# A change to a kernel

A Trainium2 kernel in raw Bass. Each change is traced through the code before it is run; then its result is given, and at the end why.

## The inputs

The reference program's inputs, by name, type and shape:

~~~text
x: float32 [32, 64, 512]
ctx_4096: float32 [32, 64, 512]
g_xattn: float32 [1]
g_ffn: float32 [1]
L0_xattn_Wq: float32 [4096, 512]
L0_xattn_Wk: float32 [1024, 512]
L0_xattn_Wv: float32 [1024, 512]
L0_xattn_Wd: float32 [512, 4096]
L0_ffn_qweight: int32 [512, 384]
L0_ffn_weight_scale: float32 [512, 1]
L0_ffn_weight_zero_point: float32 [512, 1]
L0_ffn_bias: float32 [512]
~~~

## The kernel

This version passes the check below. Parts that the changes do not touch are left out, as marked.

~~~python
from contextlib import ExitStack
import concourse.bass as bass
from concourse import mybir
F32 = mybir.dt.float32
F16 = mybir.dt.float16
I32 = mybir.dt.int32
ALU = mybir.AluOpType
ACT = mybir.ActivationFunctionType
AX = mybir.AxisListType
P = 128
B, S, D = 32, 64, 512
HEADS, GROUPS, DK = 32, 8, 128
HPG = HEADS // GROUPS
KC = D // P
TOKENS = B * S
BT = 512
BLOCKS = TOKENS // BT
TILES = BT // P
BPB = BT // S
# ... lines 20 to 26 stand in the diff
Q_SCALE = 2.0 ** -15
K_SCALE = 2.0 ** -20
P_SCALE = 2.0 ** 10
# ... lines 30 to 35 left out
def build(nc, x, ctxT, wqT, wkT, wvT, wdT, g_x, g_f, qw, w_scale, w_zero, bias, out):
    with ExitStack() as stack:
        def sb(name, shape, dt=F32):
            return stack.enter_context(nc.sbuf_tensor(name, shape, dt))
        def bank(name):
            return stack.enter_context(nc.psum_tensor(name, [P, BT], F32))
        def sem(name):
            return stack.enter_context(nc.semaphore(name))
        xacc = sb("xacc", [P, BLOCKS * TILES, D])
        xT = sb("xT", [P, 2, KC, TOKENS], F16)
        cT = sb("cT", [P, 2, KC, TOKENS], F16)
        raw_q = sb("raw_q", [P, HPG, KC, DK])
        raw_k = sb("raw_k", [P, KC, DK])
        raw_v = sb("raw_v", [P, KC, DK])
        raw_d = sb("raw_d", [P, HPG, D])
        wq = sb("wq", [P, 2, HPG, KC, DK], F16)
        wk = sb("wk", [P, 2, KC, DK], F16)
        wv = sb("wv", [P, 2, KC, DK], F16)
        wd = sb("wd", [P, 2, HPG, D], F16)
        q = sb("q", [P, 2, BPB, HPG, S], F16)
        k = sb("k", [P, 2, BT], F16)
        v_nat = sb("v_nat", [P, TILES, 2, DK], F16)
        v_dup = sb("v_dup", [P, 2, BPB, 2, DK], F16)
        sc = sb("sc", [P, PAIRS, BPB, S])
        pr = sb("pr", [P, PAIRS, BPB, 2, S], F16)
        pT = sb("pT", [P, BPB, HPG, S], F16)
        att = sb("att", [P, 2, HPG, BT], F16)
        shared = sb("shared", [P, 4096])
        c_raw = shared[:, :].rearrange("p (s n) -> p s n", s=2)
        ff_raw = shared[:, 0:1536].bitcast(I32).rearrange("p (c n) -> p c n", c=3)
# ... lines 66 to 74 stand in the diff
        row_sum = sb("row_sum", [P, PAIRS, BPB])
        row_inv = sb("row_inv", [P, PAIRS, BPB])
        gates = sb("gates", [P, 2])
        tg = sb("tg", [P, 2])
        tgy = sb("tgy", [P, 1])
        w_max = sb("w_max", [P, 4])
        w_all = sb("w_all", [P, 4])
        w_grd = sb("w_grd", [P, 4])
        w_pow = sb("w_pow", [P, 4])
        w_inv = sb("w_inv", [P, 4])
        w_mul = sb("w_mul", [P, 4])
# ... lines 86 to 94 left out
        c_mul = sb("c_mul", [P, BLOCKS])
        bn = sb("bn", [P, TILES, 6])
        mv = sb("mv", [P, TILES, 2])
# ... lines 98 to 100 left out
        rstd = sb("rstd", [P, TILES])
        x_sum = sb("x_sum", [P, BLOCKS * TILES])
        pa = [bank("pa0"), bank("pa1")]
        py = [bank("py0"), bank("py1")]
# ... lines 105 to 114 stand in the diff
        stored = sem("stored")
        const_0 = sem("const_0")
        const_ok = sem("const_ok")
        tanh_ok = sem("tanh_ok")
        tgy_ok = sem("tgy_ok")
        w_max_ok = sem("w_max_ok")
        w_max_seen = sem("w_max_seen")
        w_red_ok = sem("w_red_ok")
        w_grd_ok = sem("w_grd_ok")
        w_pow_ok = sem("w_pow_ok")
        w_inv_ok = sem("w_inv_ok")
        w_mul_ok = sem("w_mul_ok")
# ... lines 127 to 130 left out
        wk_hi, wk_lo = sem("wk_hi"), sem("wk_lo")
        wv_hi, wv_lo = sem("wv_hi"), sem("wv_lo")
        wd_hi, wd_lo = sem("wd_hi"), sem("wd_lo")
# ... lines 134 to 139 stand in the diff
        xn_ok = sem("xn_ok")
        x_hi, x_lo = sem("x_hi"), sem("x_lo")
        xT_mm = sem("xT_mm")
# ... lines 143 to 155 left out
        pT_mm, pT_ok = sem("pT_mm"), sem("pT_ok")
        av_mm, av_hi, av_lo = sem("av_mm"), sem("av_hi"), sem("av_lo")
        y_mm, y_ok = sem("y_mm"), sem("y_ok")
# ... lines 159 to 165 stand in the diff
        def groups(eng, step):
            for tb in range(BLOCKS):
                step(0, tb, True, False)
            with eng.Fori(1, GROUPS - 1) as g:
                for tb in range(BLOCKS):
                    step(g, tb, False, False)
            for tb in range(BLOCKS):
# ... lines 173 to 178 stand in the diff
        @block.sync
        def _(sp):
            def load_x(tb):
# ... lines 182 to 194 stand in the diff
                sp.wait_ge(v_hi, m + 1)
                sp.wait_ge(v_lo, m + 1)
                for half in range(2):
# ... lines 198 to 205 stand in the diff
            load_ctx(0)
            load_x(1)
            load_ctx(1)
            load_x(2)
            load_x(3)
            duplicate_v(0, 0)
            load_ctx(2)
            def step(g, tb, first, last):
                _, tbm, m = following(g, tb)
                if first and tb == 1:
                    load_ctx(3)
                if not last and tb == 0:
                    sp.wait_ge(wq_hi, 4 * (g + 1))
                    sp.wait_ge(wq_lo, 4 * (g + 1))
                    sp.wait_ge(wk_hi, g + 1)
# ... lines 221 to 233 stand in the diff
                    sp.dma_start(ff_rows[:, BIAS_ROW, :], bias.partition_broadcast(P)).then_inc(ff_ld, 16)
                if last and tb > 1:
                    store(tb - 2)
                if not (last and tb == BLOCKS - 1):
# ... lines 238 to 244 stand in the diff
            store(BLOCKS - 1)
            sp.wait_ge(stored, 16 * BLOCKS * TILES)
        @block.gpsimd
        def _(pool):
# ... lines 249 to 251 left out
            pool.affine_select(out=ident[:, :], in_=ident[:, :], compare_op=ALU.not_equal, fill=1.0, base=0,
                               pattern=[[-1, P]], channel_multiplier=1).then_inc(const_ok, 1)
            for half in range(2):
                pool.wait_ge(const_ok, half + 1)
                rows = mask[half * S:(half + 1) * S, 0, :]
                pool.affine_select(out=rows, in_=rows, compare_op=ALU.is_ge, fill=MASKED, base=0,
                                   pattern=[[-1, S]], channel_multiplier=1).then_inc(const_ok, 1)
            def reduce_ctx(tb):
# ... lines 260 to 281 stand in the diff
                for t in range(tb * TILES, (tb + 1) * TILES):
                    if t == 0:
                        pool.wait_ge(row_ok, 3)
                    pool.wait_ge(xn_ok, BLOCKS * TILES + t + 1)
                    pool.tensor_tensor(xacc[:, t, :], xacc[:, t, :], ff_rows[:, BIAS_ROW, :],
                                       ALU.add).then_inc(xb_ok, 1)
# ... lines 288 to 290 left out
        def _(act):
            def split_ctx(tb):
                act.wait_ge(c_ld[tb], 16)
# ... lines 294 to 306 stand in the diff
            def split_wd(g):
                wait(act, y_mm, 16 * g)
                for h in range(HPG):
                    act.activation(wd[:, HI, h, :], raw_d[:, h, :], ACT.Copy, scale=w_mul[:, 3:4]).then_inc(wd_hi, 1)
            def q_part(m, h):
                act.wait_ge(q_mm, 4 * m + h + 1)
                act.activation(q[:, HI, :, h, :], pa[h % 2][:, :].rearrange("p (b s) -> p b s", b=BPB), ACT.Copy,
                               scale=Q_SCALE).then_inc(q_hi, 1)
            def k_part(m):
                act.wait_ge(k_mm, m + 1)
                act.activation(k[:, HI, :], pa[0][:, :], ACT.Copy, scale=K_SCALE).then_inc(k_hi, 1)
            def v_part(m, par):
                act.wait_ge(v_mm, m + 1)
                wait(act, v_dup_ld[1 - par], 32 * (m + par))
                act.activation(v_nat[:, :, HI, :], pa[1][:, :].rearrange("p (t n) -> p t n", t=TILES), ACT.Copy,
# ... lines 322 to 329 stand in the diff
                at = t % (BLOCKS * TILES) * P
                act.copy(xT[:, :, :, at:at + P],
                         av[t % 2][:, :].bitcast(F16).rearrange("p (c k n) -> p c k n", c=2, k=KC)).then_inc(xT_ok, 1)
# ... lines 333 to 335 left out
            def p_part(n, p):
                act.wait_ge(norm_ok, 2 * n + p + 1)
                act.copy(pr[:, p, :, HI, :], sc[:, p, :, :]).then_inc(p_hi, 1)
            def p_transposed(n, p):
                act.wait_ge(pT_mm, 2 * n + p + 1)
                act.copy(pT[:, :, 2 * p:2 * p + 2, :],
                         pp[:, :].bitcast(F16).rearrange("p (b e s) -> p b e s", b=BPB, e=2)).then_inc(pT_ok, 1)
            def av_part(n, j):
                act.wait_ge(av_mm, 4 * n + j + 1)
                for bb in range(2):
                    at = (2 * j + bb) * S
                    last = act.activation(att[:, HI, :, at:at + S],
# ... lines 348 to 360 stand in the diff
                        split_wq(g, h)
# ... lines 362 to 387 stand in the diff
                ahead = not (last and tb == BLOCKS - 1)
                reweigh = tb == 2 and not last
                ln = (tb + 2) * TILES if first and tb < 2 else (BLOCKS + tb - 1) * TILES if last and tb > 0 else None
                if ahead:
                    q_part(m, 0)
                exp(n, 0)
                if tb == 0:
                    if not first:
                        act.wait_ge(wd_ld, 16 * (g + 1))
                    split_wd(g)
                if ahead:
# ... lines 399 to 409 stand in the diff
                if ahead:
# ... lines 411 to 434 stand in the diff
                dve.wait_ge(red_ok, count)
                dve.tensor_scalar(guarded[:, cols], raw[:, cols], 1e-30, None, ALU.max).then_inc(grd_ok, 1)
                dve.wait_ge(grd_ok, count)
                dve.tensor_scalar(pow2[:, cols].bitcast(I32), guarded[:, cols].bitcast(I32), EXPONENT, None,
                                  ALU.bitwise_and).then_inc(pow_ok, 1)
                dve.wait_ge(pow_ok, count)
                dve.reciprocal(inverse[:, cols], pow2[:, cols]).then_inc(inv_ok_, 1)
                dve.wait_ge(inv_ok_, count)
                dve.tensor_scalar(factor[:, cols], inverse[:, cols], W_SCALE, None, ALU.mult).then_inc(mul_ok, 1)
            def ctx_max(tb):
# ... lines 445 to 464 stand in the diff
                                         raw_d[:, :, :].rearrange("p h n -> p (h n)"))):
                    if i not in which:
                        continue
                    if i == 3:
# ... lines 469 to 481 stand in the diff
                    dve.tensor_copy(w_now[:, :], w_prod[:, :]).then_inc(w_now_ok, 1)
                    dve.wait_ge(w_now_ok, g + 1)
                dve.tensor_scalar(f_score[:, cols], c_pow[:, cols], w_now[:, 0:1], SCORE_UNSCALE,
                                  ALU.mult, ALU.mult).then_inc(f_ok, 1)
                wait(dve, y_ok, 16 * g)
                dve.tensor_scalar(f_y[:, cols], c_pow[:, cols], w_now[:, 1:2], tgy[:, 0:1],
                                  ALU.mult, ALU.mult).then_inc(f_ok, 1)
                dve.wait_ge(f_ok, count)
            def lo_part(out, in0, scale, hi, done):
                dve.scalar_tensor_tensor(out=out, in0=in0, scalar=scale, in1=hi,
                                         op0=ALU.mult, op1=ALU.subtract).then_inc(done, 1)
            def split_wq(g, h):
                dve.wait_ge(wq_hi, 4 * g + h + 1)
                lo_part(wq[:, LO, h, :, :], raw_q[:, h, :, :], w_mul[:, 0:1], wq[:, HI, h, :, :], wq_lo)
# ... lines 496 to 505 left out
            def q_part(m, h):
                dve.wait_ge(q_hi, 4 * m + h + 1)
                lo_part(q[:, LO, :, h, :], pa[h % 2][:, :].rearrange("p (b s) -> p b s", b=BPB), Q_SCALE,
                        q[:, HI, :, h, :], q_lo)
# ... lines 510 to 516 left out
            def scores(n, tb, p):
                dve.wait_ge(s_mm, 2 * n + p + 1)
                dve.scalar_tensor_tensor(out=sc[:, p, :, :], in0=ps[:, :].rearrange("p (b s) -> p b s", b=BPB),
                                         scalar=f_score[:, tb:tb + 1], in1=mask[:, :, :].to_broadcast([P, BPB, S]),
                                         op0=ALU.mult, op1=ALU.add).then_inc(s_masked, 1)
# ... lines 522 to 524 left out
                dve.tensor_tensor(sc[:, p, :, :], sc[:, p, :, :],
                                  row_max[:, p, :].unsqueeze(2).to_broadcast([P, BPB, S]),
                                  ALU.subtract).then_inc(shifted, 1)
            def normalise(n, p):
                dve.wait_ge(exp_ok, 2 * n + p + 1)
                dve.tensor_reduce(row_sum[:, p, :], sc[:, p, :, :], AX.X, ALU.add).then_inc(sum_ok, 1)
# ... lines 531 to 533 left out
                dve.scalar_tensor_tensor(out=sc[:, p, :, :], in0=sc[:, p, :, :], scalar=P_SCALE,
                                         in1=row_inv[:, p, :].unsqueeze(2).to_broadcast([P, BPB, S]),
                                         op0=ALU.mult, op1=ALU.mult).then_inc(norm_ok, 1)
            def p_part(n, p):
                dve.wait_ge(p_hi, 2 * n + p + 1)
                dve.tensor_tensor(pr[:, p, :, LO, :], sc[:, p, :, :], pr[:, p, :, HI, :],
                                  ALU.subtract).then_inc(p_lo, 1)
            def av_part(n, j):
                dve.wait_ge(av_hi, 4 * n + j + 1)
                for bb in range(2):
                    at = (2 * j + bb) * S
                    last = dve.scalar_tensor_tensor(
                        out=att[:, LO, :, at:at + S],
                        in0=av[j % 2][:, bb * 256:(bb + 1) * 256].rearrange("p (h s) -> p h s", h=HPG),
                        scalar=AV_SCALE, in1=att[:, HI, :, at:at + S], op0=ALU.mult, op1=ALU.subtract)
                last.then_inc(av_lo, 1)
            def y_part(n, tb, j):
                dve.wait_ge(y_mm, 4 * n + j + 1)
# ... lines 552 to 565 stand in the diff
                dve.wait_ge(mv_ok, TILES * (call + 1))
                count = 13 * call
                def chained(ins):
                    nonlocal count
                    count += 1
                    ins.then_inc(rs_ok, 1)
                    dve.wait_ge(rs_ok, count)
                chained(dve.tensor_scalar(var_e[:, :], mv[:, :, 1], LN_EPS, None, ALU.add))
                chained(dve.tensor_scalar(rs[:, 4, :].bitcast(I32), var_e[:, :].bitcast(I32), 1, None,
                                          ALU.logical_shift_right))
                chained(dve.tensor_scalar(rs[:, 0, :].bitcast(I32), rs[:, 4, :].bitcast(I32), -1.0, float(RSQRT_MAGIC),
                                          ALU.mult, ALU.add))
                for i in range(3):
                    y = rs[:, i, :]
                    chained(dve.tensor_tensor(rs_t[:, 0, :], y, y, ALU.mult))
                    chained(dve.scalar_tensor_tensor(out=rs_t[:, 1, :], in0=rs_t[:, 0, :], scalar=-0.5, in1=var_e[:, :],
                                                     op0=ALU.mult, op1=ALU.mult))
# ... lines 583 to 596 stand in the diff
                for j, (word, shift) in enumerate(((0, 0), (0, 6), (1, 0), (2, 0))):
                    dve.tensor_scalar(xn[:, j % 2, :].bitcast(I32), ff_raw[:, word, :], shift, 63,
                                      ALU.logical_shift_right, ALU.bitwise_and).then_inc(ffw_int, 1)
                    dve.wait_ge(ffw_int, j + 1)
                    dve.tensor_copy(ff_w[:, j, :], xn[:, j % 2, :].bitcast(I32)).then_inc(ffw_ok, 1)
                dve.tensor_scalar(ff_rows[:, ZERO_ROW, :], ff_rows[:, ZERO_ROW, :], -1.0, None,
                                  ALU.mult).then_inc(row_ok, 1)
                dve.tensor_scalar(ff_rows[:, SCALE_ROW, :], ff_rows[:, SCALE_ROW, :], tg[:, 1:2], 1.0 / XN_SCALE,
# ... lines 605 to 644 stand in the diff
                ahead = not (last and tb == BLOCKS - 1)
                reweigh = tb == 2 and not last
                ln = (tb + 2) * TILES if first and tb < 2 else (BLOCKS + tb - 1) * TILES if last and tb > 0 else None
                if first:
                    if tb == 0:
                        dve.wait_ge(const_ok, 3)
                    unscale(g, slice(tb, tb + 1), 2 * (tb + 1))
                elif tb == 0:
                    unscale(g, slice(0, BLOCKS), 2 * BLOCKS + 2 * g)
                scores(n, tb, 0)
                if ahead:
                    q_part(m, 0)
                scores(n, tb, 1)
# ... lines 658 to 700 stand in the diff
                            split_wq(g + 1, 2 * j)
                            split_wq(g + 1, 2 * j + 1)
# ... lines 703 to 716 stand in the diff
            def product(out, stationary, moving, count):
                for i in range(count):
                    for a, b in PASSES:
                        last = pe.matmul(out, stationary(a, i), moving(b, i),
                                         start=(i == 0 and (a, b) == PASSES[0]),
                                         stop=(i == count - 1 and (a, b) == PASSES[-1]))
                return last
            def q_unit(gm, tbm, m, h, in_first):
                pe.wait_ge(wq_hi, 4 * gm + h + 1)
                pe.wait_ge(wq_lo, 4 * gm + h + 1)
                if h == 0:
                    if in_first:
                        pe.wait_ge(xT_ok, TILES * (tbm + 1))
                    wait(pe, k_hi, m)
                    wait(pe, k_lo, m)
                elif h == 1:
                    wait(pe, v_hi, m)
                    wait(pe, v_lo, m)
# ... lines 735 to 737 left out
                product(pa[h % 2][:, :], lambda a, i: wq[:, a, h, i, :], lambda b, i: xT[:, b, i, toks(tbm)],
                        KC).then_inc(q_mm, 1)
            def k_unit(gm, tbm, m, in_first):
                pe.wait_ge(wk_hi, gm + 1)
# ... lines 742 to 748 stand in the diff
                        KC).then_inc(k_mm, 1)
            def v_unit(gm, tbm, m, tiles):
# ... lines 751 to 755 left out
                for t in tiles:
                    at = tbm * BT + t * P
                    last = product(pa[1][:, t * P:(t + 1) * P], lambda a, i: cT[:, a, i, at:at + P],
                                   lambda b, i: wv[:, b, i, :], KC)
                if TILES - 1 in tiles:
                    last.then_inc(v_mm, 1)
            def score_unit(n, p):
# ... lines 763 to 767 left out
                wait(pe, s_masked, 2 * n + p)
# ... lines 769 to 775 left out
            def p_transpose(n, p):
                pe.wait_ge(p_hi, 2 * n + p + 1)
                pe.wait_ge(p_lo, 2 * n + p + 1)
                wait(pe, pT_ok, 2 * n + p)
# ... lines 780 to 784 left out
            def av_unit(n, par, j):
# ... lines 786 to 788 left out
                wait(pe, av_hi, 4 * n + j - 1)
                wait(pe, av_lo, 4 * n + j - 1)
# ... lines 791 to 797 left out
            def y_unit(g, n, j):
# ... lines 799 to 803 left out
                wait(pe, y_ok, 4 * n + j - 1)
                product(py[j % 2][:, :], lambda a, h: att[:, a, h, j * P:(j + 1) * P],
                        lambda b, h: wd[:, b, h, :], HPG).then_inc(y_mm, 1)
            def ln_transpose(t, av_before):
                pe.wait_ge(x_hi, t + 1)
                pe.wait_ge(x_lo, t + 1)
                wait(pe, xT_ok, t - 1)
                wait(pe, av_hi, av_before)
                wait(pe, av_lo, av_before)
                bank16 = av[t % 2][:, :].bitcast(F16)
# ... lines 814 to 822 stand in the diff
            def ffn_unit(t, y_before):
                if t == 0:
                    pe.wait_ge(ffw_ok, 4)
                pe.wait_ge(xT_ok, BLOCKS * TILES + t + 1)
                if t % TILES < 2:
                    pe.wait_ge(y_ok, y_before)
                wait(pe, f_zero, t - 1)
                for i in range(KC):
                    for a in (HI, LO):
                        last = pe.matmul(py[t % 2][:, :], xT[:, a, i, t * P:(t + 1) * P], ff_w[:, i, :],
                                         start=(i == 0 and a == HI), stop=(i == KC - 1 and a == LO))
# ... lines 834 to 845 left out
            def step(g, tb, first, last):
                n = 4 * g + tb
                gm, tbm, m = following(g, tb)
                ahead = not (last and tb == BLOCKS - 1)
                in_first = first and tbm > 0
                ln = (tb + 2) * TILES if first and tb < 2 else (BLOCKS + tb - 1) * TILES if last and tb > 0 else None
# ... lines 852 to 878 left out
                if ffn:
                    pe.wait_ge(f_zero, (tb - 1) * TILES)
# ... lines 881 to 927 left out
~~~

## The check

Each version is built for the chip and then run in the instruction-level simulator with its race detector on. The run must end, and the outputs must be finite and agree with the reference within bounds. A version can fail by a data race, a semaphore race, a deadlock, NaN or inf, wrong values, a read of memory that it has not written, or a refusal by the build. The simulator fills memory that was never written with NaN and refuses most reads of bytes that still belong to an earlier tile. The race detector takes semaphore waits and drains, with what follows from them, as order. Queue order serves between TensorE's matmuls and transposes, except in the row-tile case below; on another engine it does not order a compute instruction's write after an earlier compute instruction's read, whatever the distance. It also counts as data races, when nothing orders them, two engines on one PSUM bank and 32-partition quadrant, reads included; two matmuls from different row tiles of one tiling mode into one bank and quadrant; and two Pool instructions in which different Q7 cores both read or both write the same 16 partitions, the cores being counted from each operand's start partition. A wait on an engine's compute instruction covers its earlier compute instructions. Most reads of SBUF or PSUM bytes last written under another tensor's name are refused, padding included.

## Change 1, to the kernel above

~~~diff
--- before.py
+++ after.py
@@ -20,7 +20,8 @@
 PAIRS = HPG // 2
 HI, LO = 0, 1
 PASSES = ((HI, HI), (HI, LO), (LO, HI))
-UNITS = 10
+SLOTS = 3
+FFN_POOL_TILES = 2 * TILES
 LN_EPS = 1e-5
 XN_SCALE = 2.0 ** 8
 W_SCALE = 2.0 ** 12
@@ -66,9 +67,9 @@
         ff_w = shared[:, 1536:2560].bitcast(F16).rearrange("p (j n) -> p j n", j=4)
         ff_rows = shared[:, 2560:4096].rearrange("p (r n) -> p r n", r=3)
         ZERO_ROW, SCALE_ROW, BIAS_ROW = range(3)
-        xn = sb("xn", [P, 2, D])
-        xs = sb("xs", [P, 2, D])
-        xh = sb("xh", [P, 2, 2, D], F16)
+        xn = sb("xn", [P, SLOTS, D])
+        xh = sb("xh", [P, SLOTS, 2, D], F16)
+        xs = [raw_k[:, :, :].rearrange("p k n -> p (k n)"), raw_v[:, :, :].rearrange("p k n -> p (k n)")]
         ident = sb("ident", [P, P], F16)
         mask = sb("mask", [P, 1, S])
         row_max = sb("row_max", [P, PAIRS, BPB])
@@ -105,10 +106,12 @@
         av = [bank("av0"), bank("av1")]
         ps = bank("ps")
         pp = bank("pp")
+        x0_ld = [sem(f"x0_ld{i}") for i in range(TILES)]
         x_ld = [sem(f"x_ld{i}") for i in range(BLOCKS)]
         c_ld = [sem(f"c_ld{i}") for i in range(BLOCKS)]
         g_ld = sem("g_ld")
-        wqkv_ld = sem("wqkv_ld")
+        wq_ld = sem("wq_ld")
+        wkv_ld = sem("wkv_ld")
         wd_ld = sem("wd_ld")
         ff_ld = sem("ff_ld")
         v_dup_ld = [sem("v_dup_ld0"), sem("v_dup_ld1")]
@@ -134,6 +137,7 @@
         c_max_ok, c_red_ok, c_grd_ok, c_pow_ok, c_inv_ok, c_mul_ok = [
             sem(s) for s in ("c_max_ok", "c_red_ok", "c_grd_ok", "c_pow_ok", "c_inv_ok", "c_mul_ok")]
         c_hi, c_lo = sem("c_hi"), sem("c_lo")
+        c_scaled = sem("c_scaled")
         bn_ok = sem("bn_ok")
         mv_ok = sem("mv_ok")
         rs_ok = sem("rs_ok")
@@ -159,7 +163,8 @@
         ffw_int, ffw_ok = sem("ffw_int"), sem("ffw_ok")
         row_ok = sem("row_ok")
         f_mm = sem("f_mm")
-        f_zero, f_scaled, xb_ok, f_out = sem("f_zero"), sem("f_scaled"), sem("xb_ok"), sem("f_out")
+        f_zero, f_scaled, xb_ok = sem("f_zero"), sem("f_scaled"), sem("xb_ok")
+        out_pool, out_dve = sem("out_pool"), sem("out_dve")
         def wait(eng, s, count):
             if not isinstance(count, int) or count > 0:
                 eng.wait_ge(s, count)
@@ -173,6 +178,8 @@
                 step(GROUPS - 1, tb, False, True)
         def following(g, tb):
             return (g, tb + 1, 4 * g + tb + 1) if tb + 1 < BLOCKS else (g + 1, 0, 4 * g + BLOCKS)
+        def scales(g):
+            return g + 2
         def toks(tb):
             return slice(tb * BT, (tb + 1) * BT)
         block = stack.enter_context(nc.Block())
@@ -182,13 +189,14 @@
                 sp.dma_start(xacc[:, tb * TILES:(tb + 1) * TILES, :],
                              x[tb * TILES:(tb + 1) * TILES].rearrange("t p d -> p t d")).then_inc(x_ld[tb], 16)
             def load_ctx(tb):
-                wait(sp, c_hi, tb - 1)
-                wait(sp, c_lo, tb - 1)
+                wait(sp, c_scaled, tb - 1)
+                wait(sp, c_lo, 4 * (tb - 1))
                 sp.dma_start(c_raw[:, tb % 2, :], ctxT[tb]).then_inc(c_ld[tb], 16)
-            def load_qkv(g):
-                sp.dma_start(raw_k[:, :, :], wkT[g].rearrange("p (k n) -> p k n", k=KC)).then_inc(wqkv_ld, 16)
-                sp.dma_start(raw_q[:, :, :, :], wqT[g].rearrange("p (h k n) -> p h k n", h=HPG, k=KC)).then_inc(wqkv_ld, 16)
-                sp.dma_start(raw_v[:, :, :], wvT[g].rearrange("p (k n) -> p k n", k=KC)).then_inc(wqkv_ld, 16)
+            def load_q(g):
+                sp.dma_start(raw_q[:, :, :, :], wqT[g].rearrange("p (h k n) -> p h k n", h=HPG, k=KC)).then_inc(wq_ld, 16)
+            def load_kv(g):
+                sp.dma_start(raw_k[:, :, :], wkT[g].rearrange("p (k n) -> p k n", k=KC)).then_inc(wkv_ld, 16)
+                sp.dma_start(raw_v[:, :, :], wvT[g].rearrange("p (k n) -> p k n", k=KC)).then_inc(wkv_ld, 16)
             def load_d(g):
                 sp.dma_start(raw_d[:, :, :], wdT[g].rearrange("p (h n) -> p h n", h=HPG)).then_inc(wd_ld, 16)
             def duplicate_v(m, par):
@@ -198,8 +206,10 @@
                     for src in range(2):
                         sp.dma_start(v_dup[half * S:(half + 1) * S, par, src::2, :, :],
                                      v_nat[src * S:(src + 1) * S, :, :, :]).then_inc(v_dup_ld[par], 16)
-            load_x(0)
-            load_qkv(0)
+            load_q(0)
+            for t in range(TILES):
+                sp.dma_start(xacc[:, t, :], x[t]).then_inc(x0_ld[t], 16)
+            load_kv(0)
             load_d(0)
             sp.dma_start(gates[:, 0:1], g_x.partition_broadcast(P)).then_inc(g_ld, 16)
             sp.dma_start(gates[:, 1:2], g_f.partition_broadcast(P)).then_inc(g_ld, 16)
@@ -221,13 +231,14 @@
                     sp.wait_ge(wk_lo, g + 1)
                     sp.wait_ge(wv_hi, g + 1)
                     sp.wait_ge(wv_lo, g + 1)
-                    load_qkv(g + 1)
+                    load_q(g + 1)
+                    load_kv(g + 1)
                     sp.wait_ge(wd_hi, 4 * (g + 1))
                     sp.wait_ge(wd_lo, 4 * (g + 1))
                     load_d(g + 1)
                 if last and tb == 0:
-                    sp.wait_ge(c_hi, BLOCKS)
-                    sp.wait_ge(c_lo, BLOCKS)
+                    sp.wait_ge(c_scaled, BLOCKS)
+                    sp.wait_ge(c_lo, 4 * BLOCKS)
                     sp.dma_start(ff_raw, qw.rearrange("c p n -> p c n")).then_inc(ff_ld, 16)
                     sp.dma_start(ff_rows[:, ZERO_ROW, :], w_zero.partition_broadcast(P)).then_inc(ff_ld, 16)
                     sp.dma_start(ff_rows[:, SCALE_ROW, :], w_scale.partition_broadcast(P)).then_inc(ff_ld, 16)
@@ -238,7 +249,10 @@
                     duplicate_v(m, tbm % 2)
             def store(tb):
                 for t in range(tb * TILES, (tb + 1) * TILES):
-                    sp.wait_ge(f_out, t + 1)
+                    if t < FFN_POOL_TILES:
+                        sp.wait_ge(out_pool, t + 1)
+                    else:
+                        sp.wait_ge(out_dve, t - FFN_POOL_TILES + 1)
                     sp.dma_start(out[t], xacc[:, t, :]).then_inc(stored, 16)
             groups(sp, step)
             store(BLOCKS - 2)
@@ -260,22 +274,56 @@
                 pool.wait_ge(c_max_ok, tb + 1)
                 pool.partition_all_reduce(c_all[:, tb:tb + 1], c_max[:, tb:tb + 1], P,
                                           bass.bass_isa.ReduceOp.max).then_inc(c_red_ok, 1)
-            def reduce_w(g):
-                pool.wait_ge(w_max_ok, 4 * (g + 1))
+            def reduce_w(maxima, cols):
+                pool.wait_ge(w_max_ok, maxima)
                 pool.sem_inc(w_max_seen, 1)
-                pool.partition_all_reduce(w_all[:, :], w_max[:, :], P,
+                pool.partition_all_reduce(w_all[:, cols], w_max[:, cols], P,
                                           bass.bass_isa.ReduceOp.max).then_inc(w_red_ok, 1)
+            def ctx_lo(tb):
+                pool.wait_ge(c_hi, tb + 1)
+                pool.wait_ge(c_scaled, tb + 1)
+                for kc in range(KC):
+                    pool.tensor_tensor(cT[:, LO, kc, toks(tb)], c_raw[:, tb % 2, kc * BT:(kc + 1) * BT],
+                                       cT[:, HI, kc, toks(tb)], ALU.subtract).then_inc(c_lo, 1)
+            def ln_lo(t):
+                pool.wait_ge(x_hi, t + 1)
+                pool.tensor_tensor(xh[:, t % SLOTS, LO, :], xn[:, t % SLOTS, :], xh[:, t % SLOTS, HI, :],
+                                   ALU.subtract).then_inc(x_lo, 1)
             pool.wait_ge(const_ok, 3)
-            reduce_w(0)
+            reduce_w(1, slice(0, 1))
             pool.wait_ge(w_red_ok, 1)
+            for t in range(3):
+                ln_lo(t)
+            pool.wait_ge(x_lo, 3)
+            reduce_w(4, slice(1, 4))
+            pool.wait_ge(w_red_ok, 2)
+            ln_lo(3)
+            pool.wait_ge(x_lo, 4)
             reduce_ctx(0)
             pool.wait_ge(c_red_ok, 1)
+            ctx_lo(0)
+            for t in range(TILES, 2 * TILES):
+                ln_lo(t)
+            pool.wait_ge(x_lo, 2 * TILES)
             reduce_ctx(1)
             def step(g, tb, first, last):
-                if first and tb in (1, 2):
-                    reduce_ctx(tb + 1)
-                if not last and tb == (2 if first else 1):
-                    reduce_w(g + 1)
+                if first and tb < 3:
+                    if tb > 0:
+                        pool.wait_ge(x_lo, (tb + 1) * TILES)
+                        reduce_ctx(tb + 1)
+                    pool.wait_ge(c_red_ok, tb + 2)
+                    ctx_lo(tb + 1)
+                if first and tb < 2:
+                    for t in range(TILES):
+                        ln_lo((tb + 2) * TILES + t)
+                if not last and tb == 1:
+                    if first:
+                        pool.wait_ge(x_lo, BLOCKS * TILES)
+                    reduce_w(4 * (g + 2), slice(0, 4))
+                if last and tb > 1:
+                    for t in range((tb - 2) * TILES, (tb - 1) * TILES):
+                        pool.wait_ge(f_scaled, t + 1)
+                        pool.tensor_tensor(xacc[:, t, :], xacc[:, t, :], xs[t % 2], ALU.add).then_inc(out_pool, 1)
                 if last and tb > 0:
                     residual(tb - 1)
             def residual(tb):
@@ -294,13 +342,15 @@
                 act.wait_ge(c_mul_ok, tb + 1)
                 act.activation(cT[:, HI, :, toks(tb)], c_raw[:, tb % 2, :].rearrange("p (k n) -> p k n", k=KC),
                                ACT.Copy, scale=c_mul[:, tb:tb + 1]).then_inc(c_hi, 1)
+                act.activation(c_raw[:, tb % 2, :], c_raw[:, tb % 2, :], ACT.Copy,
+                               scale=c_mul[:, tb:tb + 1]).then_inc(c_scaled, 1)
             def split_wq(g, h):
                 if h == 0:
-                    act.wait_ge(w_mul_ok, g + 1)
+                    act.wait_ge(w_mul_ok, scales(g) if not isinstance(g, int) or g > 0 else 1)
                 act.activation(wq[:, HI, h, :, :], raw_q[:, h, :, :], ACT.Copy,
                                scale=w_mul[:, 0:1]).then_inc(wq_hi, 1)
             def split_wk(g):
-                act.wait_ge(w_mul_ok, g + 1)
+                act.wait_ge(w_mul_ok, scales(g))
                 act.activation(wk[:, HI, :, :], raw_k[:, :, :], ACT.Copy, scale=w_mul[:, 1:2]).then_inc(wk_hi, 1)
             def split_wv(g):
                 act.activation(wv[:, HI, :, :], raw_v[:, :, :], ACT.Copy, scale=w_mul[:, 2:3]).then_inc(wv_hi, 1)
@@ -322,8 +372,8 @@
                                scale=K_SCALE).then_inc(v_hi, 1)
             def ln_hi(t, summed):
                 act.wait_ge(xn_ok, t + 1)
-                wait(act, xT_mm, t - 1)
-                act.activation(xh[:, t % 2, HI, :], xn[:, t % 2, :], ACT.Copy,
+                wait(act, xT_mm, t - SLOTS + 1)
+                act.activation(xh[:, t % SLOTS, HI, :], xn[:, t % SLOTS, :], ACT.Copy,
                                accum_out=x_sum[:, t - BLOCKS * TILES:t - BLOCKS * TILES + 1] if summed else None).then_inc(x_hi, 1)
             def ln_out(t):
                 act.wait_ge(xT_mm, t + 1)
@@ -348,13 +398,6 @@
                                           av[j % 2][:, bb * 256:(bb + 1) * 256].rearrange("p (h s) -> p h s", h=HPG),
                                           ACT.Copy, scale=AV_SCALE)
                 last.then_inc(av_hi, 1)
-            def block_tiles(tb, base, summed):
-                t0 = base + tb * TILES
-                ln_hi(t0, summed)
-                for t in range(t0 + 1, t0 + TILES):
-                    ln_hi(t, summed)
-                    ln_out(t - 1)
-                ln_out(t0 + TILES - 1)
             def next_weights(g, part):
                 if part == 0:
                     for h in range(HPG):
@@ -362,26 +405,34 @@
                 else:
                     split_wk(g)
                     split_wv(g)
-            block_tiles(0, 0, False)
+            def flow(t0, summed, i):
+                kind, t = ((ln_hi, 0), (ln_hi, 1), (ln_hi, 2), (ln_out, 0), (ln_hi, 3), (ln_out, 1), (ln_out, 2),
+                           (ln_out, 3))[i]
+                if kind is ln_hi:
+                    ln_hi(t0 + t, summed)
+                else:
+                    ln_out(t0 + t)
+            next_weights(0, 0)
+            for i in range(8):
+                flow(0, False, i)
             act.wait_ge(g_ld, 32)
             act.activation(tg[:, :], gates[:, :], ACT.Tanh).then_inc(tanh_ok, 1)
-            next_weights(0, 0)
             next_weights(0, 1)
             split_ctx(0)
             q_part(0, 0)
             q_part(0, 1)
-            ln_hi(TILES, False)
+            flow(TILES, False, 0)
+            flow(TILES, False, 1)
             q_part(0, 2)
-            ln_hi(TILES + 1, False)
-            ln_out(TILES)
+            flow(TILES, False, 2)
+            flow(TILES, False, 3)
             q_part(0, 3)
-            ln_hi(TILES + 2, False)
-            ln_out(TILES + 1)
+            flow(TILES, False, 4)
+            flow(TILES, False, 5)
             k_part(0)
-            ln_hi(TILES + 3, False)
-            ln_out(TILES + 2)
+            flow(TILES, False, 6)
             v_part(0, 0)
-            ln_out(TILES + 3)
+            flow(TILES, False, 7)
             def step(g, tb, first, last):
                 n = 4 * g + tb
                 gm, tbm, m = following(g, tb)
@@ -399,11 +450,11 @@
                     q_part(m, 1)
                 p_part(n, 0)
                 exp(n, 1)
+                if first and tb < 3:
+                    split_ctx(tb + 1)
                 if ahead:
                     q_part(m, 2)
                 p_part(n, 1)
-                if first and tb < 3:
-                    split_ctx(tb + 1)
                 if ahead:
                     q_part(m, 3)
                 p_transposed(n, 0)
@@ -411,24 +462,27 @@
                     k_part(m)
                 p_transposed(n, 1)
                 av_part(n, 0)
+                if ln is not None:
+                    flow(ln, last, 0)
                 av_part(n, 1)
+                if ln is not None:
+                    flow(ln, last, 1)
                 if ahead:
                     v_part(m, tbm % 2)
+                if ln is not None:
+                    flow(ln, last, 2)
                 av_part(n, 2)
                 if reweigh:
                     next_weights(g + 1, 0)
-                if ln is not None:
-                    ln_hi(ln, last)
                 av_part(n, 3)
                 if reweigh:
                     next_weights(g + 1, 1)
                 if ln is not None:
-                    for t in range(ln + 1, ln + TILES):
-                        ln_hi(t, last)
-                        ln_out(t - 1)
-                    ln_out(ln + TILES - 1)
+                    for i in range(3, 8):
+                        flow(ln, last, i)
             groups(act, step)
-            block_tiles(BLOCKS - 1, BLOCKS * TILES, True)
+            for i in range(8):
+                flow((2 * BLOCKS - 1) * TILES, True, i)
         @block.vector
         def _(dve):
             def power_of_two(raw, guarded, pow2, inverse, factor, cols, red_ok, grd_ok, pow_ok, inv_ok_, mul_ok, count):
@@ -445,20 +499,14 @@
                 dve.wait_ge(c_ld[tb], 16)
                 dve.tensor_reduce(c_max[:, tb:tb + 1], c_raw[:, tb % 2, :], AX.X, ALU.max,
                                   apply_absolute_value=True).then_inc(c_max_ok, 1)
-            def ctx_lo(tb):
+            def ctx_scale(tb):
                 power_of_two(c_all, c_grd, c_pow, c_inv, c_mul, slice(tb, tb + 1),
                              c_red_ok, c_grd_ok, c_pow_ok, c_inv_ok, c_mul_ok, tb + 1)
-                dve.wait_ge(c_mul_ok, tb + 1)
-                dve.wait_ge(c_hi, tb + 1)
-                for kc in range(KC):
-                    last = dve.scalar_tensor_tensor(out=cT[:, LO, kc, toks(tb)],
-                                                    in0=c_raw[:, tb % 2, kc * BT:(kc + 1) * BT],
-                                                    scalar=c_mul[:, tb:tb + 1], in1=cT[:, HI, kc, toks(tb)],
-                                                    op0=ALU.mult, op1=ALU.subtract)
-                last.then_inc(c_lo, 1)
             def weight_max(g, which):
                 if 0 in which:
-                    dve.wait_ge(wqkv_ld, 48 * (g + 1))
+                    dve.wait_ge(wq_ld, 16 * (g + 1))
+                if 1 in which:
+                    dve.wait_ge(wkv_ld, 32 * (g + 1))
                 for i, raw in enumerate((raw_q[:, :, :, :].rearrange("p h k n -> p (h k n)"),
                                          raw_k[:, :, :].rearrange("p k n -> p (k n)"),
                                          raw_v[:, :, :].rearrange("p k n -> p (k n)"),
@@ -469,13 +517,14 @@
                         dve.wait_ge(wd_ld, 16 * (g + 1))
                     dve.tensor_reduce(w_max[:, i:i + 1], raw, AX.X, ALU.max,
                                       apply_absolute_value=True).then_inc(w_max_ok, 1)
-            def weight_scale(g):
-                power_of_two(w_all, w_grd, w_pow, w_inv, w_mul, slice(0, 4),
-                             w_red_ok, w_grd_ok, w_pow_ok, w_inv_ok, w_mul_ok, g + 1)
+            def weight_scale(g, cols, count):
+                power_of_two(w_all, w_grd, w_pow, w_inv, w_mul, cols,
+                             w_red_ok, w_grd_ok, w_pow_ok, w_inv_ok, w_mul_ok, count)
+            def weight_products(g, count):
                 for i in range(2):
                     dve.tensor_tensor(w_prod[:, i:i + 1], w_pow[:, 2 * i:2 * i + 1], w_pow[:, 2 * i + 1:2 * i + 2],
                                       ALU.mult).then_inc(w_prod_ok, 1)
-                dve.wait_ge(w_mul_ok, g + 1)
+                dve.wait_ge(w_mul_ok, count)
             def unscale(g, cols, count):
                 if cols.start == 0:
                     dve.wait_ge(w_prod_ok, 2 * (g + 1))
@@ -552,14 +601,16 @@
                 t = tb * TILES + j
                 dve.scalar_tensor_tensor(out=xacc[:, t, :], in0=py[j % 2][:, :], scalar=f_y[:, tb:tb + 1],
                                          in1=xacc[:, t, :], op0=ALU.mult, op1=ALU.add).then_inc(y_ok, 1)
+            def ln_bn(tb, t, second):
+                if second:
+                    dve.wait_ge(y_ok, 4 * (BLOCKS * (GROUPS - 1) + tb) + t + 1)
+                elif tb == 0:
+                    dve.wait_ge(x0_ld[t], 16)
+                else:
+                    dve.wait_ge(x_ld[tb], 16)
+                dve.bn_stats(bn[:, t, :], xacc[:, tb * TILES + t, :]).then_inc(bn_ok, 1)
             def ln_stats(tb, second):
                 call = tb + (BLOCKS if second else 0)
-                if second:
-                    dve.wait_ge(y_ok, 4 * (BLOCKS * (GROUPS - 1) + tb + 1))
-                else:
-                    dve.wait_ge(x_ld[tb], 16)
-                for t in range(TILES):
-                    dve.bn_stats(bn[:, t, :], xacc[:, tb * TILES + t, :]).then_inc(bn_ok, 1)
                 for t in range(TILES):
                     dve.wait_ge(bn_ok, TILES * call + t + 1)
                     dve.bn_aggr(mv[:, t, :], bn[:, t, :]).then_inc(mv_ok, 1)
@@ -583,14 +634,15 @@
                     chained(dve.scalar_tensor_tensor(out=rs[:, i + 1, :], in0=rs_t[:, 1, :], scalar=1.5, in1=y,
                                                      op0=ALU.add, op1=ALU.mult))
                 chained(dve.tensor_scalar(rstd[:, :], rs[:, 3, :], XN_SCALE, None, ALU.mult))
-            def ln_tile(t):
-                wait(dve, x_hi, t - 1)
+            def ln_norm(t):
+                wait(dve, x_lo, t - SLOTS + 1)
                 at = t % TILES
-                dve.tensor_scalar(xn[:, t % 2, :], xacc[:, t % (BLOCKS * TILES), :], mv[:, at, 0:1], rstd[:, at:at + 1],
-                                  ALU.subtract, ALU.mult).then_inc(xn_ok, 1)
+                dve.tensor_scalar(xn[:, t % SLOTS, :], xacc[:, t % (BLOCKS * TILES), :], mv[:, at, 0:1],
+                                  rstd[:, at:at + 1], ALU.subtract, ALU.mult).then_inc(xn_ok, 1)
+            def ln_lo(t):
+                dve.wait_ge(x_hi, t + 1)
                 dve.wait_ge(xn_ok, t + 1)
-                dve.wait_ge(x_hi, t + 1)
-                dve.tensor_tensor(xh[:, t % 2, LO, :], xn[:, t % 2, :], xh[:, t % 2, HI, :],
+                dve.tensor_tensor(xh[:, t % SLOTS, LO, :], xn[:, t % SLOTS, :], xh[:, t % SLOTS, HI, :],
                                   ALU.subtract).then_inc(x_lo, 1)
             def ffn_weights():
                 dve.wait_ge(ff_ld, 64)
@@ -605,40 +657,56 @@
                                   ALU.mult, ALU.mult).then_inc(row_ok, 1)
                 dve.tensor_scalar(ff_rows[:, BIAS_ROW, :], ff_rows[:, BIAS_ROW, :], tg[:, 1:2], None,
                                   ALU.mult).then_inc(row_ok, 1)
-            def ffn_out(t):
+            def ffn_scaled(t):
+                wait(dve, out_pool, min(t - 1, FFN_POOL_TILES))
                 dve.wait_ge(f_mm, t + 1)
-                dve.scalar_tensor_tensor(out=xs[:, t % 2, :], in0=ff_rows[:, ZERO_ROW, :],
-                                         scalar=x_sum[:, t:t + 1],
+                dve.scalar_tensor_tensor(out=xs[t % 2], in0=ff_rows[:, ZERO_ROW, :], scalar=x_sum[:, t:t + 1],
                                          in1=py[t % 2][:, :], op0=ALU.mult, op1=ALU.add).then_inc(f_zero, 1)
                 dve.wait_ge(f_zero, t + 1)
-                dve.tensor_tensor(xs[:, t % 2, :], xs[:, t % 2, :], ff_rows[:, SCALE_ROW, :],
-                                  ALU.mult).then_inc(f_scaled, 1)
+                dve.tensor_tensor(xs[t % 2], xs[t % 2], ff_rows[:, SCALE_ROW, :], ALU.mult).then_inc(f_scaled, 1)
+            def ffn_out(t):
+                ffn_scaled(t)
                 dve.wait_ge(f_scaled, t + 1)
                 dve.wait_ge(xb_ok, t + 1)
-                dve.tensor_tensor(xacc[:, t, :], xacc[:, t, :], xs[:, t % 2, :], ALU.add).then_inc(f_out, 1)
+                dve.tensor_tensor(xacc[:, t, :], xacc[:, t, :], xs[t % 2], ALU.add).then_inc(out_dve, 1)
+            weight_max(0, (0,))
+            ln_bn(0, 0, False)
+            ln_bn(0, 1, False)
+            weight_scale(0, slice(0, 1), 1)
+            ln_bn(0, 2, False)
+            ln_bn(0, 3, False)
             ln_stats(0, False)
+            for t in range(SLOTS):
+                ln_norm(t)
+            weight_max(0, (1, 2))
+            ln_norm(SLOTS)
+            split_wq(0, 0)
+            weight_max(0, (3,))
+            ctx_max(0)
+            split_wq(0, 1)
+            weight_scale(0, slice(1, 4), 2)
+            weight_products(0, 2)
+            split_wq(0, 2)
+            split_wq(0, 3)
+            ctx_scale(0)
             for t in range(TILES):
-                ln_tile(t)
-            weight_max(0, range(4))
-            ctx_max(0)
-            weight_scale(0)
-            for h in range(HPG):
-                split_wq(0, h)
+                ln_bn(1, t, False)
             split_wk(0)
             split_wv(0)
-            ctx_lo(0)
+            q_part(0, 0)
+            ln_stats(1, False)
+            q_part(0, 1)
+            for t in range(SLOTS):
+                ln_norm(TILES + t)
+            q_part(0, 2)
             dve.wait_ge(tanh_ok, 1)
             dve.tensor_scalar(tgy[:, :], tg[:, 0:1], Y_UNSCALE, None, ALU.mult).then_inc(tgy_ok, 1)
             dve.wait_ge(tgy_ok, 1)
-            q_part(0, 0)
-            ln_stats(1, False)
-            for h in range(1, HPG):
-                q_part(0, h)
-                ln_tile(TILES + h - 1)
+            q_part(0, 3)
+            ln_norm(TILES + SLOTS)
+            ctx_max(1)
             k_part(0)
-            ln_tile(2 * TILES - 1)
             v_part(0)
-            ctx_max(1)
             def step(g, tb, first, last):
                 n = 4 * g + tb
                 gm, tbm, m = following(g, tb)
@@ -658,43 +726,54 @@
                 normalise(n, 0)
                 if ahead:
                     q_part(m, 1)
+                if first and tb < 3:
+                    ctx_scale(tb + 1)
                 p_part(n, 0)
-                if first and tb in (1, 2):
-                    ctx_max(tb + 1)
                 normalise(n, 1)
                 if ahead:
                     q_part(m, 2)
                 p_part(n, 1)
-                if first and tb < 3:
-                    ctx_lo(tb + 1)
-                if reweigh and not first:
-                    weight_scale(g + 1)
+                if reweigh:
+                    weight_scale(g + 1, slice(0, 4), scales(g + 1))
+                    weight_products(g + 1, scales(g + 1))
                 if last and tb > 1:
+                    for t in range((tb - 2) * TILES, (tb - 1) * TILES):
+                        ffn_scaled(t)
+                if ln is not None:
                     for t in range(TILES):
-                        ffn_out((tb - 2) * TILES + t)
+                        ln_bn(ln // TILES % BLOCKS, t, last)
                 if ahead:
                     q_part(m, 3)
                 if tb == 0:
                     split_wd(g)
                 if ahead:
                     k_part(m)
-                if reweigh and first:
-                    weight_max(g + 1, range(4))
                 if ln is not None:
                     ln_stats(ln // TILES % BLOCKS, last)
+                    for t in range(SLOTS):
+                        ln_norm(ln + t)
+                low = ln is not None and last
                 av_part(n, 0)
+                if low:
+                    ln_lo(ln)
                 av_part(n, 1)
+                if low:
+                    ln_lo(ln + 1)
                 if ahead:
                     v_part(m)
-                if reweigh and first:
-                    weight_scale(g + 1)
+                if low:
+                    ln_lo(ln + 2)
                 for j in range(TILES):
-                    if ln is not None:
-                        ln_tile(ln + j)
                     y_part(n, tb, j)
+                    if last and tb == BLOCKS - 1:
+                        ln_bn(tb, j, True)
                     if j < 2:
                         av_part(n, j + 2)
-                    if tb == 1 and not first and not last:
+                    if ln is not None and j == 0:
+                        ln_norm(ln + SLOTS)
+                    if low and j == 1:
+                        ln_lo(ln + 3)
+                    if tb == 1 and not last:
                         weight_max(g + 1, ((0,), (1, 2), (3,), ())[j])
                     if reweigh:
                         if j < 2:
@@ -703,14 +782,21 @@
                         elif j == 2:
                             split_wk(g + 1)
                             split_wv(g + 1)
+                    if first and tb < 2 and j == 2:
+                        ctx_max(tb + 2)
                 if last and tb == 0:
                     ffn_weights()
             groups(dve, step)
             ln_stats(BLOCKS - 1, True)
-            for t in range((BLOCKS - 1) * TILES, BLOCKS * TILES):
-                ln_tile(BLOCKS * TILES + t)
+            t0 = (BLOCKS - 1) * TILES
+            for t in range(SLOTS):
+                ln_norm(BLOCKS * TILES + t0 + t)
+            for t in range(t0, t0 + TILES):
+                ln_lo(BLOCKS * TILES + t)
+                if t == t0:
+                    ln_norm(BLOCKS * TILES + t0 + SLOTS)
                 ffn_out(t - TILES)
-            for t in range((BLOCKS - 1) * TILES, BLOCKS * TILES):
+            for t in range(t0, t0 + TILES):
                 ffn_out(t)
         @block.tensor
         def _(pe):
@@ -742,7 +828,7 @@
                 pe.wait_ge(wk_lo, gm + 1)
                 if in_first:
                     pe.wait_ge(c_hi, tbm + 1)
-                    pe.wait_ge(c_lo, tbm + 1)
+                    pe.wait_ge(c_lo, 4 * (tbm + 1))
                 pe.wait_ge(q_hi, 4 * m + 3)
                 pe.wait_ge(q_lo, 4 * m + 3)
                 product(pa[0][:, :], lambda a, i: wk[:, a, i, :], lambda b, i: cT[:, b, i, toks(tbm)],
@@ -814,9 +900,9 @@
                 for c in (HI, LO):
                     for i in range(KC):
                         if t < BLOCKS * TILES:
-                            part = xh[:, t % 2, c, i * P:(i + 1) * P]
+                            part = xh[:, t % SLOTS, c, i * P:(i + 1) * P]
                         else:
-                            part = xh[:, t % 2, c, :].rearrange("p (i j) -> p j i", j=KC)[:, i, :]
+                            part = xh[:, t % SLOTS, c, :].rearrange("p (i j) -> p j i", j=KC)[:, i, :]
                         at = (c * KC + i) * P
                         last = pe.transpose(bank16[:, at:at + P], part, ident[:, :])
                 last.then_inc(xT_mm, 1)
~~~

### Trace

1. Hunks in order.
   - Constants: `UNITS` goes; `SLOTS = 3` and `FFN_POOL_TILES = 8` arrive.
   - `xn` and `xh` get 3 slots; `xs` becomes views of `raw_k` and `raw_v`.
   - Semaphores: `x0_ld[4]`, `wq_ld`, `wkv_ld`, `c_scaled`, `out_pool` and `out_dve` are new; `wqkv_ld` and `f_out` go. `scales(g) = g + 2` is added.
   - Sync: loads are split and reordered, `load_ctx` waits on `c_scaled` and `c_lo` in fours, and `store` picks between two semaphores.
   - Pool: `reduce_w` is split, `ctx_lo`, `ln_lo` for tiles 0 to 15 and the first 8 output additions move here.
   - ScalarE: `split_ctx` gains a second activation writing `c_raw` in place; the `flow` order is new.
   - VectorE: `ctx_scale`, `weight_products`, `ln_bn`, `ln_norm`, `ffn_scaled`, and a new start and step order.
   - TensorE: `c_lo` is counted in fours and `xh` is indexed modulo 3.

2. Space. `xn` grows from 4096 to 6144 bytes per partition, `xh` from 4096 to 6144, and 4096 bytes of `xs` disappear. The net is 0 for these buffers. Each view of `raw_k` or `raw_v` is 4 × 128 = 512 fp32, which fits D.

3. Weight scales at the start. Does column 0 arrive before it is used? `weight_max(0, (0,))` makes `w_max_ok` 1. Pool's `reduce_w(1, slice(0, 1))` makes `w_red_ok` 1, and `weight_scale(0, slice(0, 1), 1)` makes `w_mul_ok` 1. ScalarE's `split_wq(0, 0)` waits for 1 and reads only column 0. The second call writes columns 1 to 3 with count 2, and `split_wk(0)` waits for `scales(0)` = 2. For g = 1 the count is 3, with maxima 4 × 2 = 8; a middle g = 4 gives 6, and the last g = 7 gives 9. The counts match.

4. Could the start hang? Pool performs `reduce_w(1)`, lows 0 to 2, then `reduce_w(4)`. VectorE's `ln_norm(3)` waits for `x_lo` 1, which Pool reaches before it asks for four maxima. ScalarE has issued all `wq` highs before `flow`, so VectorE's `split_wq(0, 0)` and the fourth maximum proceed. `ln_hi(3)` waits for `xT_mm` 1, supplied from tile 0's high and low halves. Then `reduce_ctx(0)` follows low 3, and `ctx_scale(0)` follows it. For block 1, Pool needs lows 4 to 7 before `reduce_ctx(1)`; VectorE issues `ln_norm(7)` before `ctx_max(1)`. No cycle appears.

5. Slots of `xn` and `xh`. Tile 3 reuses slot 0: `wait(dve, x_lo, 1)` covers Pool's read of tile 0, and Pool itself waited for `x_hi` 1, covering ScalarE's read. `ln_hi(3)` waits for `xT_mm` 1, covering the transpose's reads. Tile 16 waits for `x_lo` 14, and tile 31 for 29. These line up.

6. Context loading and its in-place scale. `split_ctx(tb)` now issues, back to back on ScalarE:
   `act.activation(cT[:, HI, :, toks(tb)], c_raw[:, tb % 2, :]..., scale=c_mul[...]).then_inc(c_hi, 1)`
   `act.activation(c_raw[:, tb % 2, :], c_raw[:, tb % 2, :], ACT.Copy, scale=c_mul[...]).then_inc(c_scaled, 1)`
   The waits on `c_ld[tb]` and `c_mul_ok` both stand before the first one. For tb = 0, the first reads the 2048 fp32 of slot 0 and the second overwrites the same 2048. Does anything hold the second until the first has finished reading? No `act.wait_ge(c_hi, 1)` or drain stands between the two. Pool's waits on both semaphores order only Pool. The check says queue order on an engine other than TensorE does not order a write after an earlier read. The Trainium skill's PSUM page calls the ScalarE queue strict FIFO, but this is issue order, which the detector does not count here. So the pair is unordered, and the same holds for tb = 1, 2 and 3 in slots 1, 0 and 1.

7. Does an indirect chain close it? `c_mul_ok` 1 comes from VectorE before either activation, so it cannot carry completion of the first. The second activation has no other wait. The suspicion stands as a data race on `c_raw`, on every schedule.

8. The consumers of this buffer. `ctx_lo` waits for `c_hi` tb + 1 and `c_scaled` tb + 1, then makes 4 `c_lo` increments. `load_ctx(2)` waits for `c_scaled` 1 and `c_lo` 4; `load_ctx(3)` for 2 and 8; the feed-forward loads for 4 and 16. Later reuse is ordered by these lines. VectorE's maximum reads `c_raw` before the Pool reduction that leads to `c_mul_ok`, so this read is ordered before the in-place write.

9. Pool's output addition. At last tb = 1 `residual(0)` writes `xacc[:, 0..3, :]` and increments `xb_ok`. At tb = 2 Pool waits for `f_scaled` t + 1 and then reads and writes the same `xacc[:, t, :]`. Is there a wait on `xb_ok`? None on Pool, and `ffn_scaled(0)` on VectorE waits for `f_mm` and `f_zero` but not for `xb_ok`. For t = 2 and later, `wait(dve, out_pool, min(t - 1, 8))` carries an `out_pool` increment issued after block 0's residual, so the chain exists. For t = 0 and 1 the count is -1 or 0 and no wait is issued. The printed lines give no order between bias addition and output addition there. This is a second, later race. The GPSIMD page's warning about differing cores does not apply, since partitions match, but it also says completion does not hold back the next Pool instruction.

10. `xs` reuse on VectorE. Tile 10 overwrites `xs[0]`, read by VectorE's output addition of tile 8. The wait for `f_zero` 10 in tile 9 belongs to a later VectorE instruction than that read, so it is covered. Tile 9 waits for `out_pool` 8, which covers Pool's read of tile 7. The old `raw_k` and `raw_v` contents were last split for g = 7, with VectorE waiting for the highs there, so ScalarE's reads are over.

11. Stores. Tiles 0 to 7 wait for `out_pool` 1 to 8; tiles 8 to 15 for `out_dve` 1 to 8. The 8 increments of each match.

12. Weighing. The start, scale counts, slots and stores hold. The in-place scale of `c_raw` comes first, in `split_ctx(0)`, with an unordered write after the preceding ScalarE read; the missing `xb_ok` order on Pool comes at the end. Values would likely be right, so the forecast is that the race detector reports a data race.

Verdict before the run: it fails with a data race (chance of passing: 4 in 100).

### Result

The version failed with a data race.

~~~text
RaceCondition: Single-core race (core 0)
READ(xacc) without proper synchronization with prior op WRITE(xacc) which is Pool instruction #75, but this READ is only synchronized with Pool instructions through #73.
Prior Instruction I-355 :  PL TensorTensor wait:S[xn_ok]>=17 out=[dt.float32@xacc_set:[[8192, 128], [1, 512]]] in=[dt.float32@xacc_set:[[8192, 128], [1, 512]], dt.float32@shared_set+3584:[[4096, 128], [1, 512]]] op=AluOpType.add  update:S[xb_ok]++1
Current Instruction I-363 :  PL TensorTensor wait:S[f_scaled]>=1 out=[dt.float32@xacc_set:[[8192, 128], [1, 512]]] in=[dt.float32@xacc_set:[[8192, 128], [1, 512]], dt.float32@raw_k_set:[[512, 128], [1, 512]]] op=AluOpType.add  update:S[out_pool]++1
~~~

## Trying a fix

Step 9 found this: `I-363` is Pool's output addition for tile 0 (`f_scaled` 1), and `I-355`, Pool #75, is its bias addition (`xn_ok` 17), while order reaches only #73. Pool needs `xb_ok` t + 1. Step 6's unordered `c_raw` overwrite gets `c_hi` likewise.

~~~diff
--- before.py
+++ after.py
@@ -324,4 +324,5 @@
                     for t in range((tb - 2) * TILES, (tb - 1) * TILES):
                         pool.wait_ge(f_scaled, t + 1)
+                        pool.wait_ge(xb_ok, t + 1)
                         pool.tensor_tensor(xacc[:, t, :], xacc[:, t, :], xs[t % 2], ALU.add).then_inc(out_pool, 1)
                 if last and tb > 0:
@@ -343,4 +344,5 @@
                 act.activation(cT[:, HI, :, toks(tb)], c_raw[:, tb % 2, :].rearrange("p (k n) -> p k n", k=KC),
                                ACT.Copy, scale=c_mul[:, tb:tb + 1]).then_inc(c_hi, 1)
+                act.wait_ge(c_hi, tb + 1)
                 act.activation(c_raw[:, tb % 2, :], c_raw[:, tb % 2, :], ACT.Copy,
                                scale=c_mul[:, tb:tb + 1]).then_inc(c_scaled, 1)
~~~

Pool issues `residual(0)` at tb 1 and `residual(1)` at tb 2, each before the output additions of its tiles, so `xb_ok` t + 1 is always reachable and orders the `xacc` accesses. `c_hi` tb + 1 comes from the activation just issued, so it cannot hang. No space or count changes. The remaining risk is a fault hidden behind this one, perhaps around Pool's reductions, whose step waits on `x_lo` leave tiles issued later uncovered. Chance of passing: 84 in 100.

The patched version passed the check.

The run confirms that the patched version passes; it was not run on a chip. `pool.wait_ge(xb_ok, t + 1)` cures the `xacc` fault. The `c_hi` wait is more order than the first run asked for: all four `split_ctx` calls came before the reported read, and no race on `c_raw` was named. It gives up only back-to-back issue of `split_ctx`'s two activations; Pool's output additions stay.

## Why change 1 failed

The rule comes from the message and the check: a Pool read after an earlier Pool write of the same bytes needs the order of a wait or an explicit drain, and queue order does not give it. Before the change the addition was on VectorE behind `dve.wait_ge(xb_ok, t + 1)`. That wait now guards only tiles 8 to 15.

Harm on a chip is not run. Both operands start at partition 0, so each Q7 core meets its own partitions, while the GPSIMD page's stale read concerns a different core.

The trace in hindsight. The trace ranked first a cause that the run did not report; step 9 held the real one as a second fault.

Steps 6, 7 and 12 are not borne out: "a data race on `c_raw`, on every schedule". The failing run passed all four `split_ctx` calls, one before the first group and three in it, and reported `xacc` in the last group. Why the detector named nothing on `c_raw` is not shown, and the patched version adds a wait there, so it does not test the pair.

Step 9 is right for tiles 0 and 1 but false in "For t = 2 and later ... the chain exists". Tiles 4 and 5 wait for `out_pool` 3 and 4, both issued before `residual(1)` at tb = 2, so the printed lines leave them uncovered too (not run). Tiles 2, 3, 6 and 7 wait for 1, 2, 5 and 6, which do cover them.

The patched version closes the step 9 fault for all eight tiles.

To carry over. When an addition moves to the engine that wrote its input, check that the old wait on that write moves with it, for each block separately, since a chain through another semaphore may cover only some tiles.
